# A change to a kernel

A Trainium2 kernel in raw Bass. Each change is traced through the code before it is run; then its result is given, and at the end why.

## The inputs

From the reference program:

~~~python
kernel_name = 'mk_gnn_preln_d4_gnn_r8_64db58'
~~~

The reference program's inputs, by name, type and shape:

~~~text
x: float32 [12500, 128]
src: int32 [200000]
dst: int32 [200000]
edge_weight: float32 [200000]
node_vec1: float32 [12500, 1]
L0_gnn_W1: float32 [128, 256]
L0_gnn_b1: float32 [256]
L0_gnn_W2: float32 [256, 128]
L0_gnn_b2: float32 [128]
L1_gnn_W: float32 [128, 128]
L1_gnn_b: float32 [128]
L2_gnn_W: float32 [128, 128]
L2_gnn_b: float32 [128]
L3_gnn_Wf: float32 [256, 1]
L3_gnn_bf: float32 [1]
L3_gnn_f_gamma: float32 [1]
L3_gnn_f_beta: float32 [1]
L3_gnn_Wg: float32 [4, 256, 32]
L3_gnn_bg: float32 [4, 32]
L3_gnn_g_gamma: float32 [4, 32]
L3_gnn_g_beta: float32 [4, 32]
L3_gnn_n_gamma: float32 [128]
L3_gnn_n_beta: float32 [128]
~~~

## The kernel

This version passes the check below. Parts that the changes do not touch are left out, as marked.

~~~python
from contextlib import ExitStack
import concourse.bass as bass
import concourse.mybir as mybir
P = 128
F = 128
GT = 8
SLOTS = 4 * GT
READY_STEP = 4
RGROUPS = 8
LEAD = 4
Z_RGROUPS = 4
Z_LEAD = 2
BLOCK = 8
GROUP = 4
ACC_BANKS = 4
M_GROUP = 3
M_BANKS = 7
M_LAG = 6
HALF = 16
BODY = 2 * HALF
CW = 7
ACW = F + 2
ZW = ACW + 1
Z_BANKS = 6
GRAM_LAG = 3
# ... lines 26 to 32 left out
class Steps:
    def __init__(self, eng, sem, start, per_round):
        self.eng, self.sem, self.start, self.n, self.per_round = eng, sem, start, 0, per_round
    def __call__(self, ins):
        self.n += 1
        ins.then_inc(self.sem, 1)
        self.eng.wait_ge(self.sem, self.start + self.n)
    def end(self):
        assert self.n == self.per_round, self.n
def gnn_kernel(nc, x, src, dst, edge_weight, node_vec1, L0_W1, L0_b1, L0_W2, L0_b2, L1_W, L1_b, L2_W, L2_b,
               Wf, bf, f_gamma, f_beta, Wg, bg, g_gamma, g_beta, n_gamma, n_beta, out):
    f32, i32, i16, u16 = mybir.dt.float32, mybir.dt.int32, mybir.dt.int16, mybir.dt.uint16
    ALU, ACT, AX = mybir.AluOpType, mybir.ActivationFunctionType, mybir.AxisListType
    DVE, PE = mybir.EngineType.DVE, mybir.EngineType.PE
# ... lines 47 to 50 left out
    NW = -(-N // P)
    NT = -(-E // P)
    ROUNDS = -(-(NT + NW) // BODY)
    NI = ROUNDS * BODY
    HALVES = 2 * ROUNDS
# ... lines 56 to 60 left out
    assert TGROUPS == -(-NT // GT) and 2 * SLOTS * ACW >= RSLOTS * F
    NTAB = NI + BODY
    CHUNKS = NW // CW
    assert CHUNKS * CW == NW and NI % P == 0 and TILES >= TROWS >= NT
    IG = NI // P
    TB = -(-TILES // P)
    RG = -(-TGROUPS // P)
# ... lines 68 to 73 stand in the diff
    PITCH = 1 << 13
    assert RSLOTS * F <= PITCH and WSLOTS * F * PITCH <= 1 << 24
    assert GT & (GT - 1) == 0 and SLOTS & (SLOTS - 1) == 0 and TB == IG and NT > (TB - 1) * P
    NPAD = NW * P
# ... lines 78 to 81 left out
    SCW = F + 1
    ctx = ExitStack()
    with ctx:
        def sb(name, shape, dt=f32):
            return ctx.enter_context(nc.sbuf_tensor(name, shape, dt))
        def sem(name):
            return ctx.enter_context(nc.semaphore(name))
        def dram(name, shape, dt=f32):
# ... lines 90 to 98 left out
        acc = sb("acc", [P, NW + 1, ACW])
# ... lines 100 to 103 left out
        zbuf_flat = rows_buf[:, SLOTS * ACW:SLOTS * (ACW + ZW)]
# ... lines 105 to 116 left out
        zero_row = sb("zero_row", [1, 512])
# ... lines 118 to 129 left out
        w_z = sb("w_z", [P, 2, SCW])
        b1c = sb("b1c", [P, HM])
        score_tab = ew_tab[:, 0:NI]
        rows_all = sb("rows", [10, max(7 * SCW, NI // 2, SPLIT * P)])
        rows = rows_all[0:1, 0:7 * SCW].rearrange("o (a f) -> o a f", f=SCW)
        WIN, SLOT = (rows_all[k:k + 1, :].bitcast(i16) for k in range(1, 3))
        READY, RELEASE = (rows_all[k:k + 1, :].bitcast(u16) for k in range(3, 5))
# ... lines 137 to 143 stand in the diff
        small = sb("small", [P, 14, NW + 1])
        stats = sb("stats", [P, CW, 6])
        mv = sb("mv", [P, 2, CW, 2])
        sc16 = sb("sc16", [P, 8, HALF])
        psum = ctx.enter_context(nc.psum_tensor("psum", [P, 8, 512], f32))
        bank = [psum[:, b, :] for b in range(8)]
        sums_flat, weights_flat = (psum[:, b:b + ACC_BANKS, :].rearrange("p b f -> p (b f)") for b in (0, ACC_BANKS))
        psum_slots = psum[:].rearrange("p b (k f) -> p (b k) f", f=F)
        s_onehot = sem("onehot_built")
        s_prod = sem("product_done")
        s_added = sem("product_added")
        s_tick = sem("tick")
# ... lines 156 to 183 left out
        def after(eng, *waits):
            for s, v in waits:
                if not (isinstance(v, int) and v <= 0):
                    eng.wait_ge(s, v)
        def gate(eng, *waits):
            after(eng, *waits)
            eng.sem_inc(s_tick, 1)
        s_const, s_pad, s_rows, s_last, s_weights, s_x, s_src, s_srcf, s_srct, s_srck = (sem(n) for n in (
            "const", "pad", "rows_copied", "last_loaded", "weights", "x_loaded", "src_loaded", "src_float", "src_transposed",
            "src_kept"))
        found_in = [sem(f"found{h}") for h in range(2)]
        got_in = [[sem(f"got_{k}{h}") for h in range(2)] for k in ("dst", "weight")]
        s_dve, s_cnt, s_wt, s_wrows, s_bias = (sem(n) for n in (
            "setup_dve", "degree_rooted", "weights_transposed", "weights_copied", "biases"))
        s_cmp, s_counted, s_starts, s_degrees, s_idx, s_conv, s_low, s_in, s_ptr, s_item = (sem(n) for n in (
            "tiles_compared", "tiles_counted", "window_tiles", "edges_after", "tile_numbers", "tile_dst_float", "edges_before",
            "edges_before_summed", "row_pointers", "item_tiles"))
# ... lines 201 to 206 stand in the diff
        src_f = ring_flat[:, ring_flat.shape[1] - TB * P:].rearrange("p (b e) -> p b e", e=P)
        LASTS = E // P
        assert NW <= P and IG * (P + 2 * NW) <= onehot_flat.shape[1] + IG * NW
        last_at = small[:, 13, 0:6 * IG].rearrange("p (k b) -> p k b", b=IG)
        last_i, last_wi, last_pi = (last_at[:, k, :].bitcast(i32) for k in range(3))
        last_w, last_p = last_at[:, 3, :], last_at[:, 4, :]
        below = onehot_flat[:, 0:IG * P].rearrange("t (b p) -> t b p", b=IG)
        same = onehot_flat[:, IG * P:IG * (P + NW)].rearrange("t (b w) -> t b w", b=IG)
        before = zbuf_flat[:, 0:IG * NW].rearrange("t (b w) -> t b w", b=IG)
# ... lines 216 to 220 left out
        tile_cnt, row_ptr, bound, item_id, item_w, item_w128, wplus1 = (small[:, k, :] for k in range(7))
        tile_idx = small[:, 11, 0:NW].bitcast(i32)
        in_tile = small[:, 8, 0:2 * CW]
# ... lines 224 to 231 stand in the diff
        tile_f = small[:, 7, 2 * CW:2 * CW + IG]
        tile_slot, tile_group = (small[:, 8, k:k + IG].bitcast(i32) for k in (2 * CW, 2 * CW + IG))
        tile_last = small[:, 9, IG:IG + RG]
        item_wi, item_wg = (small[:, 9, IG + RG + k * IG:IG + RG + (k + 1) * IG].bitcast(i32) for k in range(2))
        tile_rslot, item_slot = (small[:, 9, IG + RG + k * IG:IG + RG + (k + 1) * IG].bitcast(i32) for k in (2, 3))
# ... lines 237 to 243 stand in the diff
        no_dst = work[0:BODY, 0, 2 * F:3 * F]
        found = ring_flat[:, 0:2 * CC].rearrange("p (b k f) -> p b k f", b=2, f=F)
        found_i = found.bitcast(i32)
        lower = work[:, 2:4, :].rearrange("p b (k f) -> p b k f", f=F)
        got = ring_flat[:, 2 * CC:2 * CC + 4 * P].rearrange("p (h k e) -> p h k e", h=2, k=2)
        dl_row = [zbuf_flat[:, LE_END + P // 2 + h * P:LE_END + P // 2 + (h + 1) * P] for h in range(2)]
# ... lines 250 to 255 stand in the diff
            return windows(ap, w).rearrange("p w f -> p (w f)")
        class LayerNorm:
            s_stats, s_mv, s_root, s_inv, s_r, s_rb, s_relu = (sem(f"norm_{k}") for k in (
                "stats", "variance", "std", "inverse", "scaled", "factors", "relu"))
            def __init__(self, before, scale, to, rows_at=None):
                self.base, self.scale, self.to = before * CHUNKS, scale, to
                rows_at = rows_at or [small[:, k, 0:2 * CW] for k in range(3)]
# ... lines 263 to 308 left out
        s_stored = sem("table_stored")
        s_stored_of = [sem(f"table_stored{h}") for h in range(2)]
        def store_tables(sp, before, ready):
            with sp.Fori(0, CHUNKS) as c:
                gate(sp, ready(c))
                sp.dma_start(node_rows(table, c), windows(acc, c * CW, CW)).then_inc(s_stored, 16)
            sp.wait_ge(s_stored, 16 * CHUNKS * (before + 1))
        gathered = [sem(f"gathered{k}") for k in range(RGROUPS)]
        s_landed = [sem(f"rows_landed{no}") for no in range(PASSES)]
        s_free = [sem(f"rows_free{no}") for no in range(PASSES)]
# ... lines 319 to 347 left out
        def table_values(eng, tab, start, n, largest):
            _, vals = nc.values_load_multi_w_load_instructions(
                tab[:, bass.ds(start, n)], engines=[eng.engine], min_val=0, max_val=largest,
                skip_runtime_bounds_check_because="the tables hold numbers of windows, slots and items")
            return vals
        def item_windows(eng, q):
            return table_values(eng, WIN, q * HALF, HALF, NW * ACW)
# ... lines 355 to 360 stand in the diff
            return table_values(eng, SLOT, q * HALF, HALF, (SLOTS - 1) * ACW), table_values(eng, READY, q * n, n, TGROUPS)
        s_cleared, s_evicted = (sem(n) for n in ("banks_cleared", "windows_evicted"))
        s_open = [sem(f"windows_open{no}") for no in range(4)]
        def acc_group(g):
            n = min(GROUP, NW - g * GROUP)
            return acc[:, g * GROUP:g * GROUP + n, 0:F], chunk(bank[g % ACC_BANKS][:, 0:n * F])
        def weight_group(g):
            n = min(GROUP, NW - g * GROUP)
            return acc[:, g * GROUP:g * GROUP + n, F], psum_slots[:, WSLOTS + g % ACC_BANKS * GROUP:WSLOTS + g % ACC_BANKS * GROUP + n, 0]
        def pass_over_edges(no, weighted, count_weights, bias=None):
            items0 = no * NI
            with nc.Block() as block:
# ... lines 373 to 393 left out
                def _(act):
                    def fill(g):
                        sums, held = acc_group(g)
                        last = nc.scalar.copy(held, sums)
                        if count_weights:
                            sums, held = weight_group(g)
# ... lines 400 to 404 left out
                    for g in range(GROUPS):
# ... lines 406 to 408 left out
                        sums, held = acc_group(g)
                        last = nc.scalar.copy(sums, held)
                        if count_weights:
                            sums, held = weight_group(g)
# ... lines 413 to 418 left out
                def _(pe):
# ... lines 420 to 422 left out
                    for q in range(HALVES):
# ... lines 424 to 426 left out
                        pe.wait_ge(s_onehot, no * HALVES + q + 1)
                        for u in range(HALF):
# ... lines 429 to 433 left out
                            held = dyn(sums_flat, plan[u] // PITCH, F)
# ... lines 435 to 441 left out
        with nc.Block() as block:
            @block.gpsimd
            def _(pool):
# ... lines 445 to 447 left out
                nc.gpsimd.memset(pads.bitcast(i32)[:, P:2 * P], FAR).then_inc(s_pad, 1)
# ... lines 449 to 469 left out
                def find(c):
                    if c >= 2:
                        pool.wait_ge(s_low, c - 1)
                    for w in range(c * CW, (c + 1) * CW):
                        pool.indirect_dma_start(
                            out=found_i[:, c % 2, w % CW, :], out_offset=None, in_=dst_rows,
                            in_offset=bass.IndirectOffsetOnAxis(ap=tile_idx[:, w:w + 1], axis=0)).then_inc(found_in[c % 2], 16)
                def get(g):
                    if g >= 2:
                        pool.wait_ge(s_tr, g - 1)
                    for k, rows_of in enumerate((dst_rows, ew_rows)):
                        o = got[:, g % 2, k, :]
                        pool.indirect_dma_start(
                            out=o.bitcast(i32) if k == 0 else o, out_offset=None, in_=rows_of,
                            in_offset=bass.IndirectOffsetOnAxis(ap=item_t[:, g:g + 1], axis=0)).then_inc(got_in[k][g % 2], 16)
# ... lines 485 to 496 left out
            def _(sp):
# ... lines 498 to 506 left out
                full = (NT - 1) * P
                for rows_of, a, pad, s_copied in ((dst_rows, dst, pads.bitcast(i32)[:, P:2 * P], s_rows),
                                                  (ew_rows, edge_weight, pads[:, 0:P], s_wrows)):
                    sp.dma_start(rows_of[0:NT - 1, :], a[0:full].rearrange("(t e) -> t e", e=P)).then_inc(s_copied, 16)
                    sp.dma_start(rows_of[NT - 1:NT, 0:ETAIL], a[full:E].rearrange("(t e) -> t e", t=1)).then_inc(s_copied, 16)
# ... lines 512 to 518 left out
                if NT - 1 > main:
                    sp.dma_start(src_i[0:NT - 1 - main, TB - 1, :], src[main * P:full].rearrange("(t e) -> t e", e=P)).then_inc(s_src, 16)
                else:
                    sp.sem_inc(s_src, 16)
                sp.dma_start(src_i[NT - 1 - main:NT - main, TB - 1, 0:ETAIL], src[full:E].rearrange("(t e) -> t e", t=1)).then_inc(s_src, 16)
                for k, b in enumerate((L0_b2, L1_b, L2_b)):
                    sp.dma_start(wide[:, k, 0:F], b.partition_broadcast(P)).then_inc(s_bias, 16)
                sp.wait_ge(s_tabk, 1)
                for k, (tab, step) in enumerate(((WIN, 1), (SLOT, 1), (READY.bitcast(i16), READY_STEP))):
                    sp.dma_start(tab[:, 0:NI // step], tabs_t[k * IG:(k + 1) * IG, step - 1::step]).then_inc(s_win, 16)
                sp.dma_start(RELEASE[:, 0:RG * P], tabs_t[3 * IG:TABS, :].bitcast(u16)).then_inc(s_win, 16)
                for k in range(2):
                    g0, g1 = k * SPLIT, min(IG, (k + 1) * SPLIT)
# ... lines 532 to 538 stand in the diff
                    sp.wait_ge(s_dlrow, g + 1)
                    sp.dma_start(dl_rows[g * P:(g + 1) * P, :], dl_row[g % 2]).then_inc(s_dlout[g % 2], 16)
# ... lines 541 to 546 stand in the diff
                    sp.wait_ge(s_dlout[h], 16 * ((IG + 1 - h) // 2))
                sp.wait_ge(s_stored, 16 * CHUNKS)
            @block.scalar
            def _(act):
# ... lines 551 to 567 left out
                for to, of in loads:
                    act.dma_start(to, of).then_inc(s_weights, 16)
# ... lines 570 to 574 left out
                nc.scalar.copy(src_f, src_i).then_inc(s_srcf, 1)
                for k, b in enumerate(range(0, TB, 4)):
                    act.wait_ge(s_srct, k + 1)
                    n = min(4, TB - b)
                    nc.scalar.copy(src_i[:, b:b + n, :], bank[7][:, 0:n * P].rearrange("p (b e) -> p b e", e=P)).then_inc(s_srck, 1)
                act.wait_ge(s_wt, 1)
                nc.scalar.copy(w_l1[:], bank[6][:, 0:F])
                nc.scalar.copy(w_l2[:], bank[6][:, F:2 * F])
                act.wait_ge(s_tabt, 1)
# ... lines 584 to 590 stand in the diff
                    last = nc.scalar.copy(gates_t[:, :, k::2], last_of)
                last.then_inc(s_tabk, 1)
                act.wait_ge(s_x, 32)
                def convert(c):
                    act.wait_ge(found_in[c % 2], 16 * CW * (c // 2 + 1))
                    nc.scalar.copy(found[:, c % 2], found_i[:, c % 2]).then_inc(s_conv, 1)
                def keep_weights(g):
                    act.wait_ge(s_tr, g + 1)
                    nc.scalar.copy(ew_tab[:, g * P:(g + 1) * P], bank[0][:, 0:P]).then_inc(s_kept, 1)
# ... lines 600 to 611 left out
            def _(dve):
# ... lines 613 to 625 left out
                for b in range(IG):
                    nc.vector.tensor_scalar(below[:, b, :], iota_col[:], last_p[:, b:b + 1], None, ALU.is_gt)
                    nc.vector.tensor_scalar(same[:, b, :], iota_col[:, 0:NW], last_w[:, b:b + 1], None, ALU.is_equal)
                    nc.vector.tensor_scalar(before[:, b, :], iota_col[:, 0:NW], last_w[:, b:b + 1], None, ALU.is_gt).then_inc(s_cmp, 1)
# ... lines 630 to 633 left out
                dve.wait_ge(s_starts, 1)
                step = Steps(dve, s_dve, 3, 10)
                step(nc.vector.tensor_tensor(bound[:, 0:NW], bank[5][:, 0:NW], wplus1[:, 0:NW], ALU.add))
                step(nc.vector.tensor_tensor(le, bound[:, 0:NW].unsqueeze(1).to_broadcast([P, IG, NW]),
# ... lines 638 to 666 stand in the diff
                step.end()
                def count_edges(c):
                    h = c % 2
                    at = slice(c * CW, (c + 1) * CW)
                    dve.wait_ge(s_conv, c + 1)
                    nc.vector.tensor_tensor(lower[:, h], found[:, h], node_id[:, at].unsqueeze(2).to_broadcast([P, CW, F]),
                                            ALU.is_lt).then_inc(s_low, 1)
                    dve.wait_ge(s_low, c + 1)
                    nc.vector.tensor_reduce(in_tile[:, h * CW:(h + 1) * CW], lower[:, h], AX.X, ALU.add).then_inc(s_in, 1)
                    dve.wait_ge(s_in, c + 1)
                    nc.vector.scalar_tensor_tensor(row_ptr[:, at], tile_cnt[:, at], float(P), in_tile[:, h * CW:(h + 1) * CW],
                                                   ALU.mult, ALU.add).then_inc(s_ptr, 1)
                def find_dl(g):
# ... lines 680 to 684 left out
                    nc.vector.tensor_scalar(dl_row[h], got[:, h, 0, :].bitcast(i32), item_w128[:, g:g + 1], None,
                                            ALU.subtract).then_inc(s_dlrow, 1)
                def keep_dl(g):
                    dve.wait_ge(s_tr, g + 1)
                    nc.vector.tensor_scalar(dl_tab[:, g * P:(g + 1) * P], bank[1][:, 0:P], 0.0, None, ALU.add).then_inc(s_dlkept, 1)
# ... lines 690 to 715 left out
            def _(pe):
# ... lines 717 to 728 left out
                for k, b in enumerate(range(0, TB, 4)):
# ... lines 730 to 732 left out
                        last = nc.tensor.transpose(bank[7][:, j * P:(j + 1) * P], src_f[:, b + j, :], ident[:])
                    last.then_inc(s_srct, 1)
                pe.wait_ge(s_tabs, 1)
# ... lines 736 to 742 stand in the diff
                    if g >= 1:
                        pe.wait_ge(s_kept, g)
                        pe.wait_ge(s_dlkept, g)
# ... lines 746 to 753 left out
        s_v, s_y, s_tr, s_kept, s_hid, s_h1, s_lin, s_rows, s_root = (sem(n) for n in (
# ... lines 755 to 758 left out
        with nc.Block() as block:
            @block.gpsimd
            def _(pool):
                def scale(c, h, _):
                    gate(pool, (s_tr, c - 1))
                    nc.gpsimd.tensor_tensor(chunk(y[h]), windows(acc, c * CW, CW), over_f(dyn(dinv, c * CW, CW)), ALU.mult).then_inc(s_y, 1)
# ... lines 765 to 821 left out
        s_y, s_x, s_tot, s_zero = (sem(n) for n in ("l1_scaled", "l1_x", "l1_total", "l1_zero"))
        h_out, zeros, y = buffers[0:2], buffers[2], buffers[4:6]
        ln = LayerNorm(1, is_node, lambda c, h, k: h_out[h][:, k * F:(k + 1) * F])
        with nc.Block() as block:
            @block.vector
            def _(dve):
                def add_conv(c, h, _):
                    gate(dve, (s_y, c + 1))
                    xc = windows(xs, c * CW, CW)
                    nc.vector.tensor_tensor(xc, xc, chunk(y[h]), ALU.add).then_inc(s_x, 1)
# ... lines 832 to 848 left out
            def _(pool):
                nc.gpsimd.memset(zeros, 0.0).then_inc(s_zero, 1)
                def scale(c, h, _):
                    gate(pool, (s_x, c - 1))
                    nc.gpsimd.tensor_tensor(chunk(y[h]), windows(acc, c * CW, CW), over_f(dyn(dinv, c * CW, CW)), ALU.mult).then_inc(s_y, 1)
# ... lines 854 to 858 left out
            def _(pe):
# ... lines 860 to 868 left out
                nc.tensor.matmul(bank[0][:, 0:F], ones[:], zeros[:, 0:F], start=False, stop=True, skip_group_check=True).then_inc(s_tot, 1)
# ... lines 870 to 878 left out
        s_y, s_sq, s_sum, s_norm, s_max, s_rn, s_tr, s_kept, s_lin, s_x, s_mask = (sem(n) for n in (
# ... lines 880 to 884 left out
        with nc.Block() as block:
            @block.gpsimd
            def _(pool):
                def difference(c, h, _):
                    gate(pool, (s_sq, c - 1), (s_tr, c - 1))
                    nc.gpsimd.tensor_tensor(chunk(y[h]), over_w(wide[:, 0, 0:F]), windows(acc, c * CW, CW), ALU.subtract).then_inc(s_y, 1)
# ... lines 891 to 895 left out
            def _(dve):
                nc.vector.tensor_tensor(deg_r, dinv2[:], is_node[:], ALU.mult).then_inc(s_mask, 1)
                dve.wait_ge(s_mask, 1)
                def sum_squares(c, h, _):
                    dve.wait_ge(s_sq, c + 1)
                    nc.vector.tensor_reduce(sumsq[h], chunk(squares[h]), AX.X, ALU.add).then_inc(s_sum, 1)
# ... lines 902 to 944 left out
        s_y, s_tr, s_kept, s_lin, s_x, s_htr, s_hkept, s_proj, s_kept1, s_kept2, s_added_h = (sem(n) for n in (
# ... lines 946 to 958 left out
        with nc.Block() as block:
            @block.gpsimd
            def _(pool):
                def scale(c, h, _):
                    gate(pool, (s_tr, c - 1))
                    nc.gpsimd.tensor_tensor(chunk(y[h]), windows(acc, c * CW, CW), over_f(dyn(dinv2, c * CW, CW)), ALU.mult).then_inc(s_y, 1)
                def add_h(c, h, _):
                    gate(pool, ln.done(c))
                    nc.gpsimd.tensor_tensor(windows(xs, c * CW, CW), windows(xs, c * CW, CW), chunk(h_out[h]), ALU.add).then_inc(s_added_h, 1)
                skewed(pool, (0, scale), (3, add_h))
            @block.vector
            def _(dve):
                def keep_projections(c, h, c2):
# ... lines 972 to 977 left out
                    nc.vector.tensor_scalar(acc[:, bass.ds(c * CW, CW), F], scores[:, :, 1], 0.0, None, ALU.add).then_inc(s_kept2, 1)
# ... lines 979 to 1010 left out
            def _(act):
# ... lines 1012 to 1020 left out
                def keep_projections(c, h, c2):
# ... lines 1022 to 1026 left out
                    nc.scalar.copy(pstage[h][:, :, SCW], dyn(node_w, c * CW, CW)).then_inc(s_kept1, 1)
# ... lines 1028 to 1036 left out
        s_dl, s_compared, s_masked, s_in, s_gram, s_gram0, s_ones = (sem(n) for n in (
            "z_dst", "z_dst_compared", "z_masks", "z_in_window", "z_gram", "z_gram_cleared", "z_ones"))
        s_zout = [sem(f"z_out{h}") for h in range(2)]
        s_scores = sem("z_scores")
# ... lines 1041 to 1050 left out
        with nc.Block() as block:
# ... lines 1052 to 1058 left out
            def _(dve):
                def compare(q, j):
# ... lines 1061 to 1066 left out
                    if j == 0:
                        dve.wait_ge(s_in, q + 1)
                        nc.vector.scalar_tensor_tensor(in_win[:, q % 2, :], d, float(P), low, ALU.is_lt, ALU.mult).then_inc(s_masked, 1)
# ... lines 1070 to 1072 left out
                for q in range(HALVES):
# ... lines 1074 to 1081 left out
                    for u in range(HALF):
# ... lines 1083 to 1086 left out
                        nc.vector.scalar_tensor_tensor(zbuf[:, h, u, 0:ACW], dyn(ring_flat, slots[u], ACW), in_win[:, h, u:u + 1],
                                                       bank[n % Z_BANKS][:, 0:ACW], ALU.mult, ALU.add).then_inc(s_added, 1)
# ... lines 1089 to 1091 left out
            def _(pe):
                nc.tensor.matmul(gram, zero_row[:, 0:P], zero_row[:, 0:ZW], start=True, stop=False, skip_group_check=True).then_inc(s_gram0, 1)
                pe.wait_ge(s_ones, 1)
                def multiply(n):
                    h, u = n // HALF % 2, n % HALF
                    pe.wait_ge(s_added, PSLOTS + n + 1)
                    nc.tensor.matmul(gram, zbuf[:, h, u, 0:F], zbuf[:, h, u, :], start=False, stop=n == NI - 1,
                                     skip_group_check=True).then_inc(s_gram, 1)
# ... lines 1100 to 1114 left out
            def _(act):
# ... lines 1116 to 1121 left out
                for q in range(HALVES):
# ... lines 1123 to 1130 left out
                    nc.scalar.copy(weight_tab[:, q * HALF:(q + 1) * HALF], zbuf[:, h, :, SCW]).then_inc(s_scores, 1)
                for h in range(2):
                    act.wait_ge(s_zout[h], 16 * (HALVES // 2))
                act.wait_ge(s_dl, 16 * HALVES)
        s_v, s_root, s_wide, s_silu, s_exp, s_sums = (sem(n) for n in ("bn_steps", "bn_root", "bn_wide", "bn_silu", "bn_exp", "bn_sums"))
# ... lines 1136 to 1140 left out
        with nc.Block() as block:
            @block.vector
            def _(dve):
# ... lines 1144 to 1158 left out
                step(nc.vector.tensor_tensor(mean, mean, rows[:, BGF, :], ALU.add))
                step(nc.vector.tensor_tensor(shift_r, rows[:, BGF, :], mean, ALU.subtract))
                step(nc.vector.tensor_tensor(shift_r, shift_r, scale_r, ALU.mult))
                step(nc.vector.tensor_tensor(shift_r, shift_r, rows[:, BETA, :], ALU.add))
# ... lines 1163 to 1169 stand in the diff
                step(nc.vector.scalar_tensor_tensor(weight_tab[:], score_tab, HUGE, weight_tab[:], ALU.min, ALU.mult))
                step.end()
            @block.scalar
# ... lines 1173 to 1180 left out
            def _(pe):
                pe.wait_ge(s_v, 3)
                nc.tensor.matmul(z_stats[0:1, 0:F], z_col, ident[:], start=True, stop=True, skip_group_check=True)
                nc.tensor.matmul(z_stats[0:1, F:SCW], ones[:, 0:1], s_col, start=True, stop=True, skip_group_check=True)
                nc.tensor.matmul(z_stats[0:1, SCW:SCW + F], ones[:, 0:1], diagonal, start=True, stop=True, skip_group_check=True)
                nc.tensor.matmul(z_stats[0:1, SCW + F:2 * SCW], ones[:, 0:1], sq_col, start=True, stop=True, skip_group_check=True).then_inc(s_sums, 1)
                pe.wait_ge(s_v, 14)
# ... lines 1188 to 1207 stand in the diff
            return eng.tensor_scalar(onehot[:, q % 2 * HALF + u, :], iota_col[:], dl_tab[:, col:col + 1],
                                     weight_tab[:, col:col + 1], ALU.is_equal, ALU.mult)
        with nc.Block() as block:
            @block.sync
            def _(sp):
                for q in range(HALVES):
                    if q >= 2:
                        sp.wait_ge(s_scaled, q - 1)
                    sp.dma_start(z_in[:, q % 2], zrows[q].rearrange("p (u f) -> p u f", f=F)).then_inc(s_z[q % 2], 16)
            @block.gpsimd
            def _(pool):
                for q in range(HALVES):
# ... lines 1220 to 1223 left out
                    last.then_inc(s_pool_onehot, 1)
            @block.vector
            def _(dve):
                def scale(q):
# ... lines 1228 to 1230 left out
                    nc.vector.tensor_tensor(msg[q % MSGS][:, :, 0:F], z_in[:, q % 2], over_w(z_scale, HALF), ALU.mult).then_inc(s_scaled, 1)
                def shift(q):
                    dve.wait_ge(s_scaled, q + 1)
                    m = msg[q % MSGS][:, :, 0:F]
                    nc.vector.tensor_tensor(m, m, over_w(z_shift, HALF), ALU.add).then_inc(s_bn, 1)
# ... lines 1236 to 1238 left out
                for q in range(HALVES):
# ... lines 1240 to 1248 left out
                    if q + 1 < HALVES and q >= 1:
                        shift(q + 1)
            @block.scalar
            def _(act):
                def silu(q):
                    act.wait_ge(s_bn, q + 1)
                    m = msg[q % MSGS][:, :, 0:F]
                    nc.scalar.activation(m, m, ACT.Silu).then_inc(s_msg, 1)
# ... lines 1257 to 1280 stand in the diff
            def _(pe):
                for b in range(M_BANKS):
                    nc.tensor.matmul(bank[b], zero_row[:, 0:P], zero_row[:], start=True, stop=True, skip_group_check=True)
                for q in range(HALVES):
                    at = pair_values(pe, SUM_AT, q, (M_BANKS - 1) * 512 + (M_GROUP - 1) * SCW)
                    pe.wait_ge(s_msg, q + 1)
                    pe.wait_ge(s_onehot, oh0 + q + 1)
                    for u in range(HALF):
                        n = q * HALF + u
# ... lines 1290 to 1296 stand in the diff
            "end_steps", "end_ones", "end_h", "end_gram", "end_stats", "end_root", "end_wide", "end_shift", "end_x_shifted",
            "end_scaled", "end_out"))
        s_y = sem("end_y")
        den, inv, h_col = small[:, 0, 0:NW], small[:, 1, 0:NW], small[:, 2, 0:1]
        mean, var, gamma, beta = (wide[:, k, 0:F] for k in range(4))
        gram = bank[0][:, 0:SCW]
        sums = bank[1][:, 0:2 * F]
# ... lines 1304 to 1308 left out
        with nc.Block() as block:
            @block.vector
            def _(dve):
                step = Steps(dve, s_v, 0, 2)
                step(nc.vector.tensor_tensor(den, acc[:, 0:NW, F], no_edges[:], ALU.add))
                nc.vector.memset(acc[:, 0:NW, F], 1.0).then_inc(s_ones, 1)
# ... lines 1315 to 1336 left out
                nc.vector.tensor_tensor(shift_row, beta, mean_sq, ALU.subtract).then_inc(s_shift, 1)
                for c in range(CHUNKS):
# ... lines 1339 to 1343 left out
                    last.then_inc(s_scaled, 1)
                    dve.wait_ge(s_scaled, c + 1)
# ... lines 1346 to 1351 left out
            def _(pool):
                pool.wait_ge(s_shift, 1)
                for c in range(CHUNKS):
                    xc = windows(xs, c * CW, CW)
                    nc.gpsimd.tensor_tensor(xc, xc, over_w(shift_row), ALU.add).then_inc(s_shifted, 1)
# ... lines 1357 to 1361 left out
            def _(pe):
# ... lines 1363 to 1369 left out
                nc.tensor.matmul(sums, ones[:], stats_in, start=True, stop=True).then_inc(s_stats, 1)
            @block.sync
            def _(sp):
                for k, row in enumerate((n_gamma, n_beta)):
                    sp.dma_start(wide[:, 2 + k, 0:F], row.partition_broadcast(P)).then_inc(s_wide, 16)
# ... lines 1375 to 1400 left out
~~~

## The check

Each version is built for the chip and then run in the instruction-level simulator with its race detector on. The run must end, and the outputs must be finite and agree with the reference within bounds. A version can fail by a data race, a semaphore race, a deadlock, NaN or inf, wrong values, a read of memory that it has not written, or a refusal by the build. The simulator fills memory that was never written with NaN and refuses most reads of bytes that still belong to an earlier tile.

## Change 1, to the kernel above

~~~diff
--- before.py
+++ after.py
@@ -68,6 +68,8 @@
     GROUPS = -(-NW // GROUP)
     M_GROUPS = NW // M_GROUP + 1
     assert (NW - 1) // M_GROUP == NW // M_GROUP and (NW + 1) % M_GROUP == 0
+    M_STEPS = (NI - 1) // M_GROUP
+    assert M_BANKS == 7 and M_GROUPS * 64 < 1 << 15
     WSLOTS = ACC_BANKS * GROUP
     WAITS = 2 * (HALF // BLOCK)
     SPLIT = -(-IG // 2)
@@ -137,7 +139,8 @@
         SUM_AT = rows_all[5:6, :].bitcast(i16)
         PLAN = [rows_all[6 + k:7 + k, 0:SPLIT * P].bitcast(i32) for k in range(2)]
         GATES = rows_all[8:9, 0:HALVES * WAITS // 2].bitcast(u16)
-        FULL_AT = rows_all[9:10, :].bitcast(i16)
+        STEP_AT = rows_all[9:10, :].bitcast(i16)
+        STEPS = rows_all[8:9, HALVES * WAITS // 2:].bitcast(u16)
         BGF, GAMMA, BETA, RT0, RT1, RT2, RT3 = range(7)
         wide = sb("wide", [P, 4, SCW])
         eps_ln = sb("eps_ln", [P, 1])
@@ -201,6 +204,7 @@
         s_tabs, s_tabt, s_tabk, s_win, s_act, s_table = (sem(n) for n in (
             "item_numbers", "item_numbers_transposed", "item_numbers_kept", "item_numbers_in", "setup_act", "first_table"))
         s_dlrow, s_tr, s_kept, s_dlkept = (sem(n) for n in ("dl_row", "transposed", "weights_kept", "dl_kept"))
+        s_steps = sem("step_table")
         s_dlout = [sem(f"dl_out{h}") for h in range(2)]
         onehot_flat = onehot[:].rearrange("p u f -> p (u f)")
         src_i = idx_tab
@@ -224,8 +228,10 @@
         item_t = small[:, 9, 0:IG].bitcast(i32)
         TABS = 3 * IG + RG
         LE_END = 2 * IG * NW + RG * (NW - 1)
-        field_at, need_at, sum_at, full_at = (small[:, 10, TABS + k * IG:TABS + (k + 1) * IG] for k in range(4))
+        field_at, need_at, sum_at, step_at = (small[:, 10, TABS + k * IG:TABS + (k + 1) * IG] for k in range(4))
+        full_at = small[:, 8, 6 * IG:7 * IG]
         full_sevens = small[:, 9, IG + RG + 4 * IG:IG + RG + 5 * IG]
+        step_bank, step_from, step_new = (small[:, 13, (6 + k) * IG:(7 + k) * IG] if k == 0 else small[:, 8, (k + 3) * IG:(k + 4) * IG] for k in range(3))
         bound_tab = sb("bound_tab", [1, GROUPS], u16)
         win_at, slot_at, ready_at = (small[:, 10, k * IG:(k + 1) * IG] for k in range(3))
         release_at = small[:, 10, 3 * IG:TABS]
@@ -237,7 +243,7 @@
         tabs_t = zbuf_flat[0:TABS, LE_END:LE_END + P // 2].bitcast(i16)
         plan_t = onehot_flat[0:IG, 0:P].bitcast(i32)
         sum_t = onehot_flat[0:IG, 2 * P:3 * P].bitcast(i16)
-        full_t = onehot_flat[0:IG, 3 * P:4 * P].bitcast(i16)
+        step_t = onehot_flat[0:IG, 3 * P:4 * P].bitcast(i16)
         gates_t = onehot_flat[0:IG, P:P + P // HALF * WAITS // 2].bitcast(u16).rearrange("g (a k) -> g a k", k=WAITS)
         deg = small[:, 11, 0:NW]
         deg_r = small[:, 12, 0:NW]
@@ -250,6 +256,9 @@
         assert 2 * CC + 4 * P <= ring_flat.shape[1] - TB * P and LE_END + P // 2 + 2 * P <= zbuf_flat.shape[1]
         le = zbuf_flat[:, IG * NW:2 * IG * NW].rearrange("p (g w) -> p g w", g=IG)
         le_g = zbuf_flat[:, 2 * IG * NW:LE_END].rearrange("p (g w) -> p g w", g=RG)
+        M_ENDS = NW // M_GROUP
+        le_m = zbuf_flat[:, zbuf_flat.shape[1] - IG * M_ENDS:].rearrange("p (g w) -> p g w", g=IG)
+        assert LE_END + P // 2 + 2 * P + IG * M_ENDS <= zbuf_flat.shape[1]
         PSPLIT = [(0, 4), (4, CW)]
         buffers = [b[:, k * CC:(k + 1) * CC] for b in (work_flat, ring_flat, onehot_flat, zbuf_flat) for k in range(4)]
         def one_window(ap, w):
@@ -355,6 +364,11 @@
         def pair_values(eng, tab, q, largest):
             pairs = table_values(eng, tab.bitcast(i32), q * HALF // 2, HALF // 2, largest << 16 | largest)
             return [nc.s_assert_within(half, 0, largest, skip_runtime_bounds_check_because="each half word holds one offset of a table")
+                    for p in pairs for half in (p % (1 << 16), p // (1 << 16))]
+        def step_values(eng, c):
+            n, largest = min(6, M_STEPS - c), M_GROUPS * 64 - 1
+            pairs = table_values(eng, STEPS.bitcast(i32), c // 2, -(-n // 2), largest << 16 | largest)
+            return [nc.s_assert_within(half, 0, largest, skip_runtime_bounds_check_because="each half word holds one step")
                     for p in pairs for half in (p % (1 << 16), p // (1 << 16))]
         def item_slots(eng, q):
             n = HALF // READY_STEP
@@ -532,7 +546,7 @@
                     sp.dma_start(PLAN[k][:, 0:(g1 - g0) * P], plan_t[g0:g1, :]).then_inc(s_win, 16)
                 sp.dma_start(GATES, gates_t.rearrange("g a k -> g (a k)")).then_inc(s_win, 16)
                 sp.dma_start(SUM_AT[:, 0:NI], sum_t[:, 0:P]).then_inc(s_win, 16)
-                sp.dma_start(FULL_AT[:, 0:NI], full_t[:, 0:P]).then_inc(s_win, 16)
+                sp.dma_start(STEP_AT[:, 0:NI], step_t[:, 0:P]).then_inc(s_steps, 16)
                 sp.wait_ge(s_added, PSLOTS)
                 sp.dma_start(dl_rows[NI:NTAB, :], no_dst).then_inc(s_win, 16)
                 for g in range(IG):
@@ -541,6 +555,8 @@
                 for c in range(CHUNKS):
                     sp.wait_ge(s_table, c + 1)
                     sp.dma_start(node_rows(table, c), windows(acc, c * CW, CW)).then_inc(s_stored, 16)
+                sp.wait_ge(s_steps, 16)
+                sp.dma_start(STEPS[:, 0:M_STEPS].bitcast(i16), STEP_AT[:, M_GROUP:M_GROUP * M_STEPS + 1:M_GROUP]).then_inc(s_win, 16)
                 sp.wait_ge(s_bias, 48)
                 sp.wait_ge(s_win, 10 * 16)
                 for h in range(2):
@@ -584,7 +600,7 @@
                 nc.scalar.copy(tabs_t, bank[2][0:TABS, 0:P])
                 items_t, ready_t, need_t = (bank[2][0:IG, k * P:(k + 1) * P] for k in range(1, 4))
                 nc.scalar.copy(plan_t, items_t)
-                for k, to in enumerate((sum_t, full_t)):
+                for k, to in enumerate((sum_t, step_t)):
                     nc.scalar.copy(to[:, 0:P], bank[3][0:IG, k * P:(k + 1) * P])
                 for k, of in enumerate((ready_t, need_t)):
                     last_of = of.rearrange("g (a b i) -> g a b i", b=HALF // BLOCK, i=BLOCK)[:, :, :, BLOCK - 1]
@@ -638,29 +654,39 @@
                                              item_id[:, 0:IG].unsqueeze(2).to_broadcast([P, IG, NW]), ALU.is_le))
                 step(nc.vector.tensor_reduce(item_w[:, 0:IG], le, AX.X, ALU.add))
                 nc.vector.tensor_reduce(full_at, le[:, :, M_GROUP - 1::M_GROUP], AX.X, ALU.add)
+                nc.vector.tensor_reduce(step_bank, le[:, :, M_GROUP - 1::M_GROUP * M_BANKS], AX.X, ALU.add)
+                nc.vector.scalar_tensor_tensor(le_m, bound[:, M_GROUP - 1:NW:M_GROUP].unsqueeze(1).to_broadcast([P, IG, M_ENDS]), float(M_GROUP),
+                                               item_id[:, 0:IG].unsqueeze(2).to_broadcast([P, IG, M_ENDS]), ALU.add, ALU.is_le)
                 nc.vector.tensor_reduce(full_sevens, le[:, :, M_GROUP * M_BANKS - 1::M_GROUP * M_BANKS], AX.X, ALU.add)
                 nc.vector.tensor_scalar(item_w128[:, 0:IG], item_w[:, 0:IG], float(P), None, ALU.mult)
                 step(nc.vector.tensor_tensor(tile_f, item_id[:, 0:IG], item_w[:, 0:IG], ALU.subtract))
+                nc.vector.tensor_reduce(step_from, le_m, AX.X, ALU.add)
+                nc.vector.scalar_tensor_tensor(step_bank, step_bank, -float(M_BANKS), full_at, ALU.mult, ALU.add)
                 nc.vector.tensor_scalar(win_at, item_w[:, 0:IG], float(ACW), None, ALU.mult)
                 nc.vector.tensor_copy(item_wi, item_w[:, 0:IG])
                 nc.vector.tensor_scalar(sum_at, item_w[:, 0:IG], float(SCW), None, ALU.mult)
                 step(nc.vector.tensor_copy(item_t, tile_f))
                 dve.sem_inc(s_item, 1)
                 nc.vector.scalar_tensor_tensor(sum_at, full_at, float(512 - M_GROUP * SCW), sum_at, ALU.mult, ALU.add)
+                nc.vector.tensor_tensor(step_new, full_at, step_from, ALU.subtract)
                 nc.vector.tensor_scalar(tile_slot, item_t, SLOTS - 1, None, ALU.bitwise_and)
                 nc.vector.tensor_scalar(tile_rslot, item_t, RSLOTS - 1, F.bit_length() - 1, ALU.bitwise_and, ALU.logical_shift_left)
                 nc.vector.tensor_scalar(item_slot, item_wi, WSLOTS - 1, None, ALU.bitwise_and)
                 step(nc.vector.tensor_scalar(tile_group, item_t, GT.bit_length() - 1, None, ALU.arith_shift_right))
+                nc.vector.scalar_tensor_tensor(step_new, step_bank, -1.0, step_new, ALU.add, ALU.mult)
+                nc.vector.scalar_tensor_tensor(step_bank, step_from, 64.0, step_bank, ALU.mult, ALU.add)
                 nc.vector.tensor_scalar(slot_at, tile_slot, float(ACW), None, ALU.mult)
                 nc.vector.tensor_scalar(ready_at, tile_group, 1.0, None, ALU.add)
                 nc.vector.scalar_tensor_tensor(field_at, item_slot, float(F * PITCH), tile_rslot, ALU.mult, ALU.add)
                 step(nc.vector.tensor_scalar(item_wg, item_wi, GROUP.bit_length() - 1, None, ALU.arith_shift_right))
                 nc.vector.tensor_scalar(need_at, item_wg, 1.0, None, ALU.add)
+                nc.vector.scalar_tensor_tensor(step_new, step_new, 8.0, step_bank, ALU.mult, ALU.add)
                 nc.vector.scalar_tensor_tensor(sum_at, full_sevens, -float(512 * M_BANKS), sum_at, ALU.mult, ALU.add)
                 nc.vector.tensor_scalar(bound_tab[:, 0:GROUPS - 1], bound[0:1, GROUP - 1:GROUP * (GROUPS - 1):GROUP], float(NI), None, ALU.min)
                 nc.vector.memset(bound_tab[:, GROUPS - 1:GROUPS], NI)
                 step(nc.vector.tensor_tensor(le_g, bank[5][:, 0:NW - 1].unsqueeze(1).to_broadcast([P, RG, NW - 1]),
                                              tile_last.unsqueeze(2).to_broadcast([P, RG, NW - 1]), ALU.is_le))
+                nc.vector.tensor_scalar(step_at, step_new, float(8 * M_BANKS + M_BANKS - 1), None, ALU.add)
                 step(nc.vector.tensor_reduce(release_at, le_g, AX.X, ALU.add))
                 step(nc.vector.scalar_tensor_tensor(release_at, release_at, 2.0, tile_last, ALU.add, ALU.add))
                 nc.vector.tensor_scalar(release_at, release_at, float(NI), None, ALU.min).then_inc(s_tabs, 1)
@@ -736,7 +762,7 @@
                 nc.tensor.transpose(bank[2][0:TABS, 0:P], small[:, 10, 0:TABS], ident[:])
                 for k, of in enumerate((field_at, ready_at, need_at)):
                     nc.tensor.transpose(bank[2][0:IG, (k + 1) * P:(k + 2) * P], of, ident[:])
-                for k, of in enumerate((sum_at, full_at)):
+                for k, of in enumerate((sum_at, step_at)):
                     last = nc.tensor.transpose(bank[3][0:IG, k * P:(k + 1) * P], of, ident[:])
                 last.then_inc(s_tabt, 1)
                 for g in range(IG):
@@ -1163,7 +1189,6 @@
                 dve.wait_ge(s_wide, 1)
                 step(nc.vector.tensor_copy(wide[:, 0:2, :], bank[7][:, 0:2 * SCW].rearrange("p (a f) -> p a f", a=2)))
                 step(nc.vector.tensor_scalar(score_tab, score_tab, wide[:, 0, F:SCW], wide[:, 1, F:SCW], ALU.mult, ALU.add))
-                nc.vector.memset(wide[:, 2, :], 0.0)
                 for b in (ring, zbuf[:].rearrange("p h u f -> p (h u) f")):
                     nc.vector.memset(b[:, :, F:SCW], 1.0)
                 dve.wait_ge(s_exp, 1)
@@ -1188,20 +1213,19 @@
                 nc.tensor.matmul(bank[7][:, 0:2 * SCW], ones[0:1, :], rows[:, RT2:RT3 + 1, :].rearrange("p a f -> p (a f)"),
                                  start=True, stop=True).then_inc(s_wide, 1)
         s_z = [sem(f"msg_z{h}") for h in range(2)]
-        s_scaled, s_bn, s_msg, s_pool_onehot, s_read, s_slot = (sem(n) for n in (
-            "msg_scaled", "msg_bn", "msg_ready", "msg_pool_onehot", "msg_group_read", "msg_group_cleared"))
+        s_scaled, s_bn, s_msg, s_pool_onehot, s_read = (sem(n) for n in (
+            "msg_scaled", "msg_bn", "msg_ready", "msg_pool_onehot", "msg_group_read"))
         no = 5
         items0 = no * NI
         z_in = work_flat[:].rearrange("p (h u f) -> p h u f", h=2, f=F)
         msg = [b[:, h * HALF:(h + 1) * HALF, :] for b in (ring, zbuf[:].rearrange("p h u f -> p (h u) f")) for h in range(2)]
         MSGS = len(msg)
-        BY_VECTOR = 8
+        BY_VECTOR = 7
         GW = M_GROUP * SCW
         z_scale, z_shift = bank[7][:, 0:F], bank[7][:, SCW:SCW + F]
-        no_sums = wide[:, 2, :].unsqueeze(1).to_broadcast([P, M_GROUP, SCW])
-        group_sums = psum[:, 0:M_BANKS, 0:GW]
+        group_sums, all_sums = psum[:, 0:M_BANKS, 0:GW], psum[:, :, 0:GW]
         sums_at = psum[:, 0:M_BANKS, :].rearrange("p b f -> p (b f)")
-        M_SLOTS = (NI - 1) // M_GROUP
+        zeros16 = zero_row[:].bitcast(mybir.dt.bfloat16)
         oh0 = (no - 1) * HALVES
         def build(eng, q, u):
             col = q * HALF + u
@@ -1257,24 +1281,20 @@
                 silu(0)
                 silu(1)
                 done = 2
-                full = [0]
-                for c in range(M_SLOTS):
+                for c in range(M_STEPS):
                     if c % 6 == 0:
-                        full = full[-1:] + list(table_values(act, FULL_AT[:, M_GROUP::M_GROUP], c, min(6, M_SLOTS - c), M_GROUPS - 1))
-                    before, after_c = full[c % 6], full[c % 6 + 1]
+                        steps = step_values(act, c)
                     act.wait_ge(s_prod, items0 + M_GROUP * (c + 1))
                     if c > 0:
-                        act.wait_ge(s_slot, c)
-                    held = group_sums[:, bass.ds((after_c + M_BANKS - 1) % M_BANKS, 1), :].rearrange("p o (k f) -> p (o k) f", f=SCW)
-                    sums = acc[:, bass.ds(before * M_GROUP, M_GROUP), 0:SCW]
+                        act.wait_ge(s_read, c)
+                    held = all_sums[:, bass.ds(steps[c % 6] // 8 % 8, 1), :].rearrange("p o (k f) -> p (o k) f", f=SCW)
+                    sums = acc[:, bass.ds(steps[c % 6] // 64 * M_GROUP, M_GROUP), 0:SCW]
                     nc.scalar.copy(sums, held).then_inc(s_read, 1)
-                    act.wait_ge(s_read, c + 1)
-                    nc.scalar.copy(held, no_sums).then_inc(s_slot, 1)
                     if done < HALVES and M_GROUP * (c + 1) >= (done - 2) * HALF + HALF // 2:
                         silu(done)
                         done += 1
                 act.wait_ge(s_prod, items0 + NI)
-                act.wait_ge(s_slot, M_SLOTS)
+                act.wait_ge(s_read, M_STEPS)
                 last = (M_GROUPS - 1) % M_BANKS
                 nc.scalar.copy(acc[:, NW + 1 - M_GROUP:NW + 1, 0:SCW], group_sums[:, last, :].rearrange("p (k f) -> p k f", f=SCW))
             @block.tensor
@@ -1290,7 +1310,12 @@
                         if u == BY_VECTOR:
                             pe.wait_ge(s_pool_onehot, q + 1)
                         if n % M_GROUP == 0 and n // M_GROUP >= M_LAG:
-                            pe.wait_ge(s_slot, n // M_GROUP - M_LAG + 1)
+                            c = n // M_GROUP - M_LAG
+                            if c % 6 == 0:
+                                steps = step_values(pe, c)
+                            pe.wait_ge(s_read, c + 1)
+                            to_clear = all_sums[:, bass.ds(steps[c % 6] % 8, 1), :].rearrange("p o f -> p (o f)")
+                            nc.tensor.matmul(to_clear, zeros16[:, 0:P], zeros16[:, 0:GW], start=True, stop=True, skip_group_check=True)
                         nc.tensor.matmul(dyn(sums_at, at[u], SCW), onehot[:, q % 2 * HALF + u, :], msg[q % MSGS][:, u, 0:SCW],
                                          start=False, stop=False, skip_group_check=True).then_inc(s_prod, 1)
         s_v, s_ones, s_h, s_gram, s_stats, s_root, s_wide, s_shift, s_shifted, s_scaled, s_out = (sem(n) for n in (
~~~

### Trace

1. The diff, in order.
   - Constants: `M_STEPS = (NI - 1) // M_GROUP`, with asserts on `M_BANKS` and range.
   - `rows_all` row 9 becomes `STEP_AT`. The tail of row 8, behind `GATES`, becomes `STEPS`.
   - New semaphore `s_steps`.
   - `full_at` moves to `small` row 8, and `step_bank`, `step_from`, `step_new` take `small` rows 13 and 8. `step_at` takes the old `full_at` columns, and `full_t` is renamed `step_t`.
   - `le_m` is placed at the end of `zbuf_flat`.
   - `step_values` unpacks two u16 steps per word.
   - SP loads `STEP_AT` on `s_steps`, then copies every third entry to `STEPS` on `s_win`.
   - ACT and PE setup renames; new DVE arithmetic.
   - The memset of `wide[:, 2, :]`, `s_slot` and `no_sums` go. `BY_VECTOR` goes from 8 to 7.
   - ACT no longer clears banks; PE clears them with a bf16 zero matmul.

2. What number does DVE encode? Let F be `full_at` at item i, and F' `step_from`. `step_bank` first counts groups 0, 7, 14..., which is ceil(F/7), then becomes F - 7*ceil(F/7), called s, in -6..0. For F=0, s=0; F=1, s=-6; F=7, s=0. Hence s+6 = (F-1) mod 7 in every case. `le_m` tests bound+3 <= item, so F' is F at item i-3. `step_new` = (s-1)(F-F'). The sum is 64F' + 8(7 + (s-1)(F-F')) + s + 6.
   - New group (F-F'=1): read bank s+6, clear bank s+6.
   - No new group: read bank 7, clear bank s+6.
   - Each window has at least one item, so three windows take at least three items and F-F' is 0 or 1. The clear bank is 0..6, never 7.

3. Are the DVE reads ordered after their writers? `full_at`, `step_bank` and `le_m` stand before `step(...tile_f)`. Their readers `step_from` and the second `step_bank` follow that wait. `step_new` follows `step(...item_t)`. The product `(step_bank - 1) * step_new` follows the `tile_group` step. The following write `step_bank = step_from*64 + step_bank` overwrites what the instruction ahead of it reads, with no wait between the two. The `*8` line follows the `item_wg` step, and `step_at` follows the `le_g` step. The `Steps` count stays 10, as no added instruction is wrapped, and `s_tabs` comes last. The reads are ordered after their writers.

4. Do the new slices overlap live data? `tile_slot` and `tile_group` occupy row 8 from 14 to 14+2*IG, and `step_from` starts at 4*IG. They are disjoint when IG >= 7. With the input shapes above, NW is 98, NT 1563 and NI 1664, so IG is 13. `le_m` lies past `LE_END + P // 2 + 2 * P` by its assert. `STEPS` has at least 3*NI/8 words behind `GATES` (HALVES*2 = NI/8 words), so 3*NI/4 halves against NI/3 needed. No overlap appears.

5. Does the table arrive? `STEP_AT[:, 3 : 3*M_STEPS+1 : 3]` has M_STEPS entries, at items 3(c+1), the last at most NI-1. SP waits `s_steps` 16 before that DMA. `s_win` loses the FULL load and gains the STEPS copy, so `10 * 16` still counts exactly: 3 tables, RELEASE, 2 plans, GATES, SUM_AT, no_dst, STEPS. All land before that block ends.

6. Does `step_values` read past the written entries? For c=0, words 0..2 give steps 0..5; for c=6, `c // 2` = 3. The last trip takes ceil(n/2) words. With M_STEPS odd the upper half of the last word is never written by this DMA. With NI = 128*IG, IG of 7, 10 or 13 gives 298, 426, 554, all even; 8 gives 341. Here IG is 13 and M_STEPS is 554, even, and with M_STEPS odd the extra half is never used as a step. PE loads only chunks with c <= M_STEPS-6, which are whole. Open only for other sizes.

7. Is the clear by PE safe? At n = 3(c+6), PE waits `s_read` c+1, so ACT's step c has read. ACT may then be in steps c+1..c+5. With F groups full at item 3(c+1), fifteen further items complete at most five, so ACT reads at most groups F..F+4, and PE accumulates at most F+5. The clear bank is F-1, equal to F+6 mod 7, distinct from all of them. Must group F+6 start before its clear? Group F-1 ends no earlier than item 3c+1 and six groups need eighteen items, so F+6 starts at 3(c+6)+1 or later. If no group is new, the same bank is cleared again, holding nothing live. First trip: n=18, c=0. Last: c = M_STEPS-6. Safe.

8. Does `start=True` break accumulation? The Trainium skill's PSUM page says such a matmul clears the written bits over the bank and sets those of the columns it writes. Columns 0:387 are set to zero and written, and `sums_at` offsets reach only two windows of 129 past the bank's start, ending at 387. Later `start=False` matmuls add onto zero. Operands are [1,128] and [1,387] bf16 from `zero_row`, the zeros PE already uses; one bank of output. Legal.

9. What does bank 7 give ACT? It holds `z_scale`, `z_shift` in 0:258, and earlier transposes of 512 columns wrote the rest. The copy goes to acc group F', and a later step that completes F', or the final copy of group M_GROUPS-1, overwrites it on the same engine, behind ACT's own `s_read` wait. Values stay right.

10. But DVE's `scale` and `shift` read bank 7 with no ordering against ACT. Does that count as a fault? No one writes bank 7 in this block, so the bytes race with nothing. The PSUM page, however, states that ACT and VectorE reads in one bank and quadrant collide on the chip, reads against reads included. Most steps complete no group, so overlap is likely. Whether the race detector treats two reads as a bank conflict is not shown. This stays the main exposure.

11. Removed waits and deadlock: `s_slot` ordered ACT's clear; PE's clear precedes its own next accumulating matmul. ACT step c needs `s_prod` 3(c+1), and PE stalls only at 3(c+6) on step c, so both advance. `silu` keeps its condition. The removed memset of `wide[:, 2, :]` fed only `no_sums`. `BY_VECTOR` 7 appears in PE's `u == BY_VECTOR`; the builders' loops are left out, and onehots 0..6 against 7..15 follow if they use the name.

12. Weighing: encoding, counts, clear distance and accumulation all close. The riskiest new access is the unordered ACT read of bank 7 beside DVE's reads, closed as a byte race by the absence of any writer of bank 7 in the block. The forecast leans to a pass, with a bank conflict as the likeliest failure.

Verdict before the run: it passes the check (chance of passing: 64 in 100).

### Result

The version failed with a data race.

~~~text
PsumBankConflict: PSUM bank conflict (core 0): Activation READ(psum) and the earlier DVE READ(psum) both use PSUM bank 7, partitions 0-31, and nothing orders them: the earlier instruction is DVE instruction #10421 and engine Activation is only synchronized with DVE instructions through #10417.
Prior Instruction I-201778 : DVE TensorTensor wait:S[msg_z0]>=32 out=[dt.float32@rows_buf_set+4160:[[8352, 128], [131, 16], [1, 128]]] in=[dt.float32@work_set:[[4096, 128], [1, 2048]], dt.float32@psum_set+3584:[[4096, 128], [0, 16], [1, 128]]] op=AluOpType.mult  update:S[msg_scaled]++1
Current Instruction I-203119 : ACT TensorCopy out=[dt.float32@acc_set:R[Activation_tmp_203140][[12870, 128], [130, 3], [1, 129]]] in=[dt.float32@psum_set:R[Activation_tmp_203130][[4096, 128], [1, 387]]]  update:S[msg_group_read]++1
~~~

## Trying a fix

Step 10 found it: DVE #10421, the `scale` multiply updating `msg_scaled`, reads `z_scale` in bank 7, unordered against ACT's `msg_group_read` copy. `shift` reads `z_shift` there too. Both rows already stand in `wide[:, 0:2, :]`; reading them there keeps bank 7 as ACT's no-group source.

~~~diff
--- before.py
+++ after.py
@@ -1223,5 +1223,5 @@
         BY_VECTOR = 7
         GW = M_GROUP * SCW
-        z_scale, z_shift = bank[7][:, 0:F], bank[7][:, SCW:SCW + F]
+        z_scale, z_shift = wide[:, 0, 0:F], wide[:, 1, 0:F]
         group_sums, all_sums = psum[:, 0:M_BANKS, 0:GW], psum[:, :, 0:GW]
         sums_at = psum[:, 0:M_BANKS, :].rearrange("p b f -> p (b f)")
~~~

The previous block copies bank 7 columns 0:2*SCW into `wide[:, 0:2, :]` under a `step` wait, so values and shapes match and DVE's two operands leave bank 7. ACT is then likely its only user in this block. The risk is a left-out line that rewrites those `wide` rows or reads bank 7, or a later fault in PE's clears that this stop hid. No count or space changes, so a pass is likely. Chance of passing: 86 in 100.

The patched version passed the check.

The run confirms that with both scale rows read from `wide` the check passes; the patched version was not run on a chip. The patch cures the fault: ACT keeps its idle read of bank 7, while `scale` and `shift` read other memory, with no wait added. No part of the change is lost. DVE's multiply and add now take two SBUF inputs each, the second through the read interface shared with Pool.

## Why change 1 failed

The message reports a breach of the rule that the Trainium skill's PSUM page gives: unordered ScalarE and VectorE reads of one bank and quadrant conflict, with no writer needed. That page reports the error and wrong data for colliding reads, so the failing version could go wrong on a chip as well (not run): a damaged `z_scale` read would enter `msg`. In the first kernel `group_sums` with `% M_BANKS` confined ACT to banks 0 to 6.

The trace in hindsight. Step 10 found the pair and then left it: "Whether the race detector treats two reads as a bank conflict is not shown." Step 12 closed it as a byte race "by the absence of any writer of bank 7 in the block", named a bank conflict the likeliest failure, and still leaned to a pass. Step 10 had itself cited the page under which reads against reads collide, and the check runs with a race detector on. With no wait ordering ACT's copy against the `scale` and `shift` of later halves, that was enough to forecast a failure.

Step 9 is right that the idle copy is overwritten, but its "Values stay right" covers only the stored sums: it does not ask what a collision does to DVE's own read of `z_scale`.

Recounted, the encoding in step 2, the `s_win` total in step 5 and the clear distance in step 7 hold. The patched version keeps all three.

To carry over. When an edit sends an engine to a PSUM bank that it did not use before, even for a dummy read, list every other engine that reads or writes that bank in the same block. Treat an unordered ScalarE read beside a VectorE read as a conflict where both touch one quadrant of the bank, although nobody writes.
